# Start-up of the macaron kernel: constant loads moved to the ScalarE queue, and the first half's gating moved ahead of the first feed-forward block

A Trainium2 kernel in raw Bass, reviewed for correctness before it was run.

## The reference

~~~python
import numpy as np
import jax
import jax.numpy as jnp
def _softmax(x, axis=-1):
    return jax.nn.softmax(x, axis=axis)
def _gelu(x):
    return jax.nn.gelu(x, approximate=True)
def _silu(x):
    return jax.nn.silu(x)
def _sigmoid(x):
    return jax.nn.sigmoid(x)
def _layernorm(x, axis=-1, eps=1e-05):
    m = jnp.mean(x, axis=axis, keepdims=True)
    v = jnp.var(x, axis=axis, keepdims=True)
    return (x - m) / jnp.sqrt(v + eps)
def _scatter_add(tgt, idx, src, axis=0):
    return tgt.at[idx].add(src)
def _segment_sum(src, seg, n):
    return jax.ops.segment_sum(src, seg, n)
kernel_name = 'mk_macaron_d1_jaxref_r8_086dac'
def setup_inputs(seed: int=0):
    np.random.seed(seed)
    _w = jnp.asarray
    def _L0_attn_setup():
        import math
        import jax, jax.numpy as jnp
        import numpy as np
        NHEAD = 16
        HEAD_DIM = 64
        D_MODEL = 128
        B, T = (2, 512)
        def _cosformer(x, Wq, bq, Wk, bk, Wv, bv, Wo, bo):
            Bsz, Tlen, _ = x.shape
            H, dh = (NHEAD, HEAD_DIM)
            Q = (x @ Wq + bq).reshape(Bsz, Tlen, H, dh)
            K = (x @ Wk + bk).reshape(Bsz, Tlen, H, dh)
            V = (x @ Wv + bv).reshape(Bsz, Tlen, H, dh)
            Qp = jax.nn.relu(Q)
            Kp = jax.nn.relu(K)
            angles = math.pi / (2.0 * Tlen) * jnp.arange(Tlen, dtype=jnp.float32)
            cosw = jnp.cos(angles)[None, :, None, None]
            sinw = jnp.sin(angles)[None, :, None, None]
            Qc, Qs = (Qp * cosw, Qp * sinw)
            Kc, Ks = (Kp * cosw, Kp * sinw)
            tm = lambda a: jnp.moveaxis(a, 1, 0)
            Qc, Qs, Kc, Ks, Vt = (tm(Qc), tm(Qs), tm(Kc), tm(Ks), tm(V))
            S0 = jnp.zeros((Bsz, H, dh, dh), dtype=x.dtype)
            z0 = jnp.zeros((Bsz, H, dh), dtype=x.dtype)
            def step(carry, inp):
                S_cos, S_sin, z_cos, z_sin = carry
                qc, qs, kc, ks_, v = inp
                S_cos = S_cos + kc[..., :, None] * v[..., None, :]
                S_sin = S_sin + ks_[..., :, None] * v[..., None, :]
                z_cos = z_cos + kc
                z_sin = z_sin + ks_
                num = jnp.einsum('bhi,bhij->bhj', qc, S_cos) + jnp.einsum('bhi,bhij->bhj', qs, S_sin)
                den = jnp.sum(qc * z_cos + qs * z_sin, axis=-1)
                den = jnp.maximum(den, 1e-06)[..., None]
                return ((S_cos, S_sin, z_cos, z_sin), num / den)
            _, out = jax.lax.scan(step, (S0, S0, z0, z0), (Qc, Qs, Kc, Ks, Vt))
            out = jnp.moveaxis(out, 0, 1).reshape(Bsz, Tlen, H * dh)
            return out @ Wo + bo
        key = jax.random.key(seed)
        ks = jax.random.split(key, 9)
        HD = NHEAD * HEAD_DIM
        s_in = 1.0 / math.sqrt(D_MODEL)
        s_out = 1.0 / math.sqrt(HD)
        return {'x': jax.random.normal(ks[0], (B, T, D_MODEL), dtype=jnp.float32), 'Wq': jax.random.normal(ks[1], (D_MODEL, HD), dtype=jnp.float32) * s_in, 'bq': jnp.zeros((HD,), dtype=jnp.float32), 'Wk': jax.random.normal(ks[2], (D_MODEL, HD), dtype=jnp.float32) * s_in, 'bk': jnp.zeros((HD,), dtype=jnp.float32), 'Wv': jax.random.normal(ks[3], (D_MODEL, HD), dtype=jnp.float32) * s_in, 'bv': jnp.zeros((HD,), dtype=jnp.float32), 'Wo': jax.random.normal(ks[4], (HD, D_MODEL), dtype=jnp.float32) * s_out, 'bo': jnp.zeros((D_MODEL,), dtype=jnp.float32)}
    _L0_attn_in = _L0_attn_setup()
    def _L0_ffn_setup():
        import jax, jax.numpy as jnp
        import numpy as np
        B, S, H, E, K, I = (4, 256, 128, 8, 2, 512)
        GATE_EPS = 1e-06
        LN_EPS = 1e-05
        key = jax.random.key(seed)
        k0, k1, k2, k3 = jax.random.split(key, 4)
        x = jax.random.normal(k0, (B, S, H), jnp.float32)
        gate_w = jax.random.normal(k1, (E, H), jnp.float32) * np.float32(np.sqrt(2.0 / (H + E)))
        expert_bias = jnp.zeros((E,), jnp.float32)
        w_up = jax.random.normal(k2, (E, I, H), jnp.float32) * np.float32(np.sqrt(2.0 / (H + I)))
        w_down = jax.random.normal(k3, (E, H, I), jnp.float32) * np.float32(np.sqrt(2.0 / (H + I)))
        return {'x': x, 'gate_w': gate_w, 'expert_bias': expert_bias, 'w_up': w_up, 'w_down': w_down}
    _L0_ffn_in = _L0_ffn_setup()
    _d = {'L0_attn_x': _L0_attn_in['x'], 'L0_attn_Wq': _L0_attn_in['Wq'], 'L0_attn_bq': _L0_attn_in['bq'], 'L0_attn_Wk': _L0_attn_in['Wk'], 'L0_attn_bk': _L0_attn_in['bk'], 'L0_attn_Wv': _L0_attn_in['Wv'], 'L0_attn_bv': _L0_attn_in['bv'], 'L0_attn_Wo': _L0_attn_in['Wo'], 'L0_attn_bo': _L0_attn_in['bo'], 'L0_ffn_gate_w': _L0_ffn_in['gate_w'], 'L0_ffn_expert_bias': _L0_ffn_in['expert_bias'], 'L0_ffn_w_up': _L0_ffn_in['w_up'], 'L0_ffn_w_down': _L0_ffn_in['w_down']}
    _x0 = _d['L0_attn_x']
    _d['L0_attn_x'] = jax.random.normal(jax.random.fold_in(jax.random.key(seed), 1), (4, 1024, 128), dtype=_x0.dtype)
    del _x0
    return _d
def reference(L0_attn_x, L0_attn_Wq, L0_attn_bq, L0_attn_Wk, L0_attn_bk, L0_attn_Wv, L0_attn_bv, L0_attn_Wo, L0_attn_bo, L0_ffn_gate_w, L0_ffn_expert_bias, L0_ffn_w_up, L0_ffn_w_down):
    def _L0_attn_ref(x, Wq, bq, Wk, bk, Wv, bv, Wo, bo):
        import math
        import jax, jax.numpy as jnp
        import numpy as np
        NHEAD = 16
        HEAD_DIM = 64
        D_MODEL = 128
        B, T = (2, 512)
        def _cosformer(x, Wq, bq, Wk, bk, Wv, bv, Wo, bo):
            Bsz, Tlen, _ = x.shape
            H, dh = (NHEAD, HEAD_DIM)
            Q = (x @ Wq + bq).reshape(Bsz, Tlen, H, dh)
            K = (x @ Wk + bk).reshape(Bsz, Tlen, H, dh)
            V = (x @ Wv + bv).reshape(Bsz, Tlen, H, dh)
            Qp = jax.nn.relu(Q)
            Kp = jax.nn.relu(K)
            angles = math.pi / (2.0 * Tlen) * jnp.arange(Tlen, dtype=jnp.float32)
            cosw = jnp.cos(angles)[None, :, None, None]
            sinw = jnp.sin(angles)[None, :, None, None]
            Qc, Qs = (Qp * cosw, Qp * sinw)
            Kc, Ks = (Kp * cosw, Kp * sinw)
            tm = lambda a: jnp.moveaxis(a, 1, 0)
            Qc, Qs, Kc, Ks, Vt = (tm(Qc), tm(Qs), tm(Kc), tm(Ks), tm(V))
            S0 = jnp.zeros((Bsz, H, dh, dh), dtype=x.dtype)
            z0 = jnp.zeros((Bsz, H, dh), dtype=x.dtype)
            def step(carry, inp):
                S_cos, S_sin, z_cos, z_sin = carry
                qc, qs, kc, ks_, v = inp
                S_cos = S_cos + kc[..., :, None] * v[..., None, :]
                S_sin = S_sin + ks_[..., :, None] * v[..., None, :]
                z_cos = z_cos + kc
                z_sin = z_sin + ks_
                num = jnp.einsum('bhi,bhij->bhj', qc, S_cos) + jnp.einsum('bhi,bhij->bhj', qs, S_sin)
                den = jnp.sum(qc * z_cos + qs * z_sin, axis=-1)
                den = jnp.maximum(den, 1e-06)[..., None]
                return ((S_cos, S_sin, z_cos, z_sin), num / den)
            _, out = jax.lax.scan(step, (S0, S0, z0, z0), (Qc, Qs, Kc, Ks, Vt))
            out = jnp.moveaxis(out, 0, 1).reshape(Bsz, Tlen, H * dh)
            return out @ Wo + bo
        return _cosformer(x, Wq, bq, Wk, bk, Wv, bv, Wo, bo)
    def _L0_ffn_ref(x, gate_w, expert_bias, w_up, w_down):
        import jax, jax.numpy as jnp
        import numpy as np
        B, S, H, E, K, I = (4, 256, 128, 8, 2, 512)
        GATE_EPS = 1e-06
        LN_EPS = 1e-05
        logits = jnp.einsum('bsh,eh->bse', x, gate_w) + expert_bias
        weights = jax.nn.softmax(logits, axis=-1)
        top_w, top_i = jax.lax.top_k(weights, K)
        top_w = top_w / (jnp.sum(top_w, axis=-1, keepdims=True) + GATE_EPS)
        sparse_w = jnp.sum(jax.nn.one_hot(top_i, E, dtype=weights.dtype) * top_w[..., None], axis=-2)
        out = jnp.zeros_like(x)
        for e in range(E):
            h = jax.nn.gelu(jnp.einsum('bsh,ih->bsi', x, w_up[e]), approximate=False)
            y = jnp.einsum('bsi,hi->bsh', h, w_down[e])
            out = out + sparse_w[..., e:e + 1] * y
        mu = jnp.mean(out, axis=-1, keepdims=True)
        var = jnp.mean(jnp.square(out - mu), axis=-1, keepdims=True)
        out = (out - mu) * jax.lax.rsqrt(var + LN_EPS)
        return out + x
    x = L0_attn_x
    x = x + 0.5 * _L0_ffn_ref(_layernorm(x, axis=-1), L0_ffn_gate_w, L0_ffn_expert_bias, L0_ffn_w_up, L0_ffn_w_down)
    x = x + _L0_attn_ref(_layernorm(x, axis=-1), L0_attn_Wq, L0_attn_bq, L0_attn_Wk, L0_attn_bk, L0_attn_Wv, L0_attn_bv, L0_attn_Wo, L0_attn_bo)
    x = x + 0.5 * _L0_ffn_ref(_layernorm(x, axis=-1), L0_ffn_gate_w, L0_ffn_expert_bias, L0_ffn_w_up, L0_ffn_w_down)
    return x
_drawn_inputs = setup_inputs
def setup_inputs(seed=0):
    import zlib
    import numpy as np
    out = dict(_drawn_inputs(seed))
    spreads = {'L0_attn_bq': (0.0, 0.1),
     'L0_attn_bk': (0.0, 0.1),
     'L0_attn_bv': (0.0, 0.1),
     'L0_attn_bo': (0.0, 0.1),
     'L0_ffn_expert_bias': (0.0, 0.1)}
    factors = {}
    for name, (base, spread) in spreads.items():
        noise = np.random.default_rng([zlib.crc32(name.encode()), seed]).standard_normal(out[name].shape)
        drawn = base * np.exp(spread * noise) if base else spread * noise
        out[name] = jnp.asarray(drawn.astype(out[name].dtype))
    for name, factor in factors.items():
        out[name] = (out[name] * factor).astype(out[name].dtype)
    return out
~~~

## The kernel before

This version passed the check below.

Parts that the change does not touch are left out, as marked.

~~~python
from contextlib import ExitStack
import numpy as np
import concourse.bass as bass
from concourse import mybir
P = 128
B, T, D = 4, 1024, 128
NTOK = B * T
NTILE = NTOK // P
TPB = 4
BLK = TPB * P
NBLK = NTOK // BLK
E, I, TOPK = 8, 512, 2
CH = I // P
PAIR = 2
NP = CH // PAIR
NPB = E * NP
H, DH = 16, 64
HD = H * DH
NHP = HD // P
VZ = DH + 1
UPB = T // BLK
LN_EPS, GATE_EPS, DEN_EPS = 1e-5, 1e-6, 1e-6
# ... lines 23 to 25 left out
ALU = mybir.AluOpType
ACT = mybir.ActivationFunctionType
AX_X = mybir.AxisListType.X
RMAX = bass.bass_isa.ReduceOp.max
CORE = 2.0 ** -23
ONE = 2.0 ** 14
FEATURE = 2.0 ** -19
BIAS_ONE = 2.0 ** 11
XSCALE = 4096.0
W_UP, W_DOWN, W_QKV, W_OUT = range(4)
def constants():
# ... lines 37 to 39 left out
    trig_rows = np.concatenate([np.tile(cos, (DH, 1)), np.tile(sin, (DH, 1))], 0)
# ... lines 41 to 48 left out
    return {
        "c_trig_rows": trig_rows,
        "c_trig_cols": trig_cols * f(FEATURE),
        "c_decay": decay * f(CORE),
        "c_ident": np.eye(P, dtype=f),
        "c_pick": pick.reshape(SPLIT3 * E, E * P),
        "c_rank": np.tile(np.arange(E, 0, -1, dtype=f), (P, 1)),
    }
def at_least(eng, sem, value):
    if isinstance(value, int) and value <= 0:
        return
    eng.wait_ge(sem, value)
def build(nc, d):
    with ExitStack() as ctx:
        def sb(name, shape, dt=F32):
            return ctx.enter_context(nc.sbuf_tensor(name, shape, dt))
        def sem(name):
            return ctx.enter_context(nc.semaphore(name))
# ... lines 67 to 75 left out
        wo_hi, wo_lo = sb("wo_hi", [P, NHP, D], F16), sb("wo_lo", [P, NHP, D], F16)
        gate_sb = sb("gate_sb", [P, E])
        gbias = sb("gbias", [P, E])
        bq_sb = sb("bq_sb", [P, H])
# ... lines 80 to 83 left out
        decay = sb("decay", [P, P])
        ident = sb("ident", [P, P])
        ident_h = sb("ident_h", [P, P], F16)
        ident_b = sb("ident_b", [P, P], BF16)
        pick = sb("pick", [P, E, P], BF16)
        rank = sb("rank", [P, E])
        largest = sb("largest", [P, 9])
        largest_all = sb("largest_all", [P, 9])
# ... lines 92 to 143 left out
        first_xT32 = [take(BLK) for _ in range(NBLK)]
        pick32 = take(E * P)[0:SPLIT3 * E, :]
        take = carve(arena_b)
        wb_sb = [take(BLK) for _ in range(2)]
# ... lines 148 to 153 left out
        q_hi, q_lo = take(2 * BLK, F16), take(2 * BLK, F16)
        k_trig = take(TPB * 2 * P)
        bias_rows = take(2 * HD, F16).rearrange("p (j f) -> p j f", j=2)[0:2]
        take = carve(arena_b)
        q_relu = [take(BLK) for _ in range(2)]
        k_relu = take(BLK)
        probs = take(2 * BLK)
        probs_hi, probs_lo = take(2 * BLK, F16), take(2 * BLK, F16)
        take = carve(arena_c)
        k_hi, k_lo = take(TPB * 2 * P, F16), take(TPB * 2 * P, F16)
        v_hi, v_lo = (take(TPB * 2 * VZ, F16).rearrange("p (c h f) -> p (c h) f", c=TPB, h=2) for _ in range(2))
        o32 = take(BLK).rearrange("p (c h f) -> p c h f", c=TPB, h=2)
        o_hi, o_lo = take(BLK, F16), take(BLK, F16)
        oT = take(2 * BLK, F16)
        s_pref = take(TPB * 2 * VZ)
        s_hi, s_lo = take(TPB * 2 * VZ, F16), take(TPB * 2 * VZ, F16)
        s_run = take(NHP * 2 * VZ).rearrange("p (n h f) -> p n h f", n=NHP, h=2)
        den = take(2 * TPB).rearrange("p (h c) -> p h c", h=2)
        rden = take(2 * TPB).rearrange("p (h c) -> p h c", h=2)
        bank = [ctx.enter_context(nc.psum_tensor(f"bank{i}", [P, 2, BLK], F32)) for i in range(4)]
        ps_first = [bank[n // 2][:, n % 2, :] for n in range(NBLK)]
        ps_pre = [bank[0], bank[1]]
        ps_y = [bank[2][:, 0, :], bank[2][:, 1, :]]
        ps_wb = bank[3][:, 0, :]
        ps_tr = bank[3][:, 1, :]
        ps_so = bank[0]
        ps_st = bank[1]
        ps_pj = [bank[2][:, 0, :], bank[2][:, 1, :]]
        ps_op = bank[3][:, 0, :]
        in_x = [sem("in_x0"), sem("in_x1")]
        in_up, in_dn, in_att = sem("in_up"), sem("in_dn"), sem("in_att")
        in_gate = sem("in_gate")
        in_const, in_tab = sem("in_const"), sem("in_tab")
        out_done = sem("out_done")
        zeroed = sem("zeroed")
        const_ready = sem("const_ready")
        first_stats, first_mean, first_var, first_rstd, first_norm, first_tr, first_hi, first_lo = (
            sem(f"first_{n}") for n in "stats mean var rstd norm tr hi lo".split())
        max_part, max_all = sem("max_part"), sem("max_all")
        scale_step = sem("scale_step")
        scale_ready = sem("scale_ready")
        split_hi = sem("split_hi")
        w_up_ready, w_dn_ready, w_att_ready = sem("w_up_ready"), sem("w_dn_ready"), sem("w_att_ready")
        arena_free = sem("arena_free")
        ln_read, ln_mean, ln_var, ln_rstd, ln_norm = (sem(f"ln_{n}") for n in "read mean var rstd norm".split())
        ln_tr, ln_copied, ln_hi, ln_lo = (sem(n) for n in ("ln_tr", "ln_copied", "ln_hi", "ln_lo"))
        gate_mm, gate_read = sem("gate_mm"), sem("gate_read")
        gate_step, gate_exp, gate_in = sem("gate_step"), sem("gate_exp"), sem("gate_in")
        sw_split, sw_tr, sw_copied = sem("sw_split"), sem("sw_tr"), sem("sw_copied")
        def ffn_sems(k):
            names = ("up_done gelu_done hi_act hi_dve lo_done down_done wb_mm wb_copied y_used "
                     "acc_done acc_tr fin_st fin_ag fin_var fin_rstd fin_z fin_sum fin_x").split()
            return {n: sem(f"{n}{k}") for n in names}
        ffn = [ffn_sems(0), ffn_sems(1)]
        names = ("pq_done pk_done pv_done q_evac q_trig_done q_hi_done q_lo_done k_trig_done k_hi_done "
                 "k_lo_done v_hi_done v_lo_done sc_done probs_done probs_hi_done probs_lo_done st_done st_step "
                 "s_ready s_hi_done s_lo_done o_done den_step o32_done o_hi_done o_lo_done otr_done "
                 "ot_copied op_done att_sum att_x s_zero").split()
        a = {n: sem(n) for n in names}
        passed = sem("passed")
        def give(eng, *sems):
            for s in sems:
                eng.sem_inc(s, 1)
        def wait_apart(eng, sem, value):
            eng.wait_ge(sem, value)
            eng.sem_inc(passed, 1)
        block = ctx.enter_context(nc.Block())
# ... lines 221 to 230 left out
        HALF = NTILE // 2
        TPI = 8
        def first_ln_stats(v, half):
            v.wait_ge(in_x[half], 16)
            for t in range(half * HALF, (half + 1) * HALF):
                i = nc.vector.bn_stats(first_st6[:, t, :], x_tok[:, t, :])
            i.then_inc(first_stats, 1)
            v.wait_ge(first_stats, half + 1)
            for t in range(half * HALF, (half + 1) * HALF):
                i = nc.vector.bn_aggr(first_mv[:, t, :], first_st6[:, t, :])
            i.then_inc(first_mean, 1)
            v.wait_ge(first_mean, half + 1)
            tiles = slice(half * HALF, (half + 1) * HALF)
            nc.vector.tensor_scalar(first_var4[:, tiles], first_mv[:, tiles, 1], LN_EPS, 4.0, ALU.add, ALU.mult
                                    ).then_inc(first_var, 1)
        def first_ln_power(g, half):
            g.wait_ge(first_var, half + 1)
            tiles = slice(half * HALF, (half + 1) * HALF)
            nc.gpsimd.tensor_tensor(first_rstdh[:, tiles], first_var4[:, tiles], minus_half[:, tiles], ALU.pow
                                    ).then_inc(first_rstd, 1)
        def first_ln_apply(v, half):
            v.wait_ge(first_rstd, half + 1)
            with v.Fori(half * HALF // TPI, (half + 1) * HALF // TPI) as i:
                for t in range(TPI):
                    tile = bass.ds(i * TPI + t, 1)
                    op = nc.vector.tensor_scalar(
                        xnh[:, tile, :].rearrange("p a d -> p (a d)"), x_tok[:, tile, :].rearrange("p a d -> p (a d)"),
                        first_mv[:, tile, 0:1].rearrange("p a s -> p (a s)"), first_rstdh[:, tile],
                        ALU.subtract, ALU.mult)
                    if t % TPB == TPB - 1:
                        op.then_inc(first_norm, 1)
        def first_transpose(pe):
            pe.wait_ge(in_gate, 16 * 2)
            for n in range(NBLK):
                pe.wait_ge(first_norm, n + 1)
                for t in range(TPB):
                    i = nc.tensor.transpose(ps_first[n][:, t * P:(t + 1) * P], xnh[:, n * TPB + t, :], ident[:])
                i.then_inc(first_tr, 1)
            for n in range(NBLK):
                pe.wait_ge(first_hi, n + 1)
                for t in range(TPB):
                    i = nc.tensor.matmul(ps_first[n][:, t * E:(t + 1) * E], first_xT32[n][:, t * P:(t + 1) * P],
                                         gate_sb[:], start=True, stop=True)
                i.then_inc(gate_mm, 1)
        def first_copy(act):
            for n in range(NBLK):
                act.wait_ge(first_tr, n + 1)
                nc.scalar.activation(first_xT32[n], ps_first[n], ACT.Copy, scale=XSCALE)
                nc.scalar.activation(xT_hi[:, n * BLK:(n + 1) * BLK], ps_first[n], ACT.Copy, scale=XSCALE
                                     ).then_inc(first_hi, 1)
        def first_low(g):
            for n in range(NBLK):
                g.wait_ge(first_hi, n + 1)
                cols = slice(n * BLK, (n + 1) * BLK)
                nc.gpsimd.tensor_tensor(xT_lo[:, cols], first_xT32[n], xT_hi[:, cols], ALU.subtract
                                        ).then_inc(first_lo, 1)
        def first_logits(v):
            for n in range(NBLK):
                v.wait_ge(gate_mm, n + 1)
                read_logits(v, n, ps_first[n], 2.0 / XSCALE)
        def read_logits(v, n, ps, scale=2.0):
            nc.vector.scalar_tensor_tensor(
                logits[:, bass.ds(n * TPB, TPB), :], ps[:, 0:TPB * E].rearrange("p (t e) -> p t e", t=TPB), scale,
                gbias[:].unsqueeze(1).to_broadcast([P, TPB, E]), ALU.mult, ALU.add).then_inc(gate_read, 1)
# ... lines 295 to 314 left out
        def ln_transpose(pe, r, n):
            pe.wait_ge(ln_norm, r * NBLK + n + 1)
            for t in range(TPB):
                i = nc.tensor.transpose(ps_tr[:, t * P:(t + 1) * P], xn_new[:, t, :], ident[:])
            i.then_inc(ln_tr, 1)
        def ln_copy(act, r, n):
# ... lines 321 to 332 left out
        def gate_product(pe, r, n):
            pe.wait_ge(ln_hi, r * NBLK + n + 2)
            for t in range(TPB):
                i = nc.tensor.matmul(ps_tr[:, t * E:(t + 1) * E], xT32[:, t * P:(t + 1) * P], gate_sb[:],
                                     start=True, stop=True)
            i.then_inc(gate_mm, 1)
# ... lines 339 to 341 left out
        GATE_BLOCKS, GATE_UNITS = (2, 3), (5, 6)
        GATE_SLOTS = (0, 3, 6, 8, 10, 12)
        GATE_STEPS_OF_UNIT = (0, 2, 3, 4, 6, 7)
        assert GATE_BLOCKS[1] < NBLK // 2 <= GATE_UNITS[0]
        GATE_BEFORE = (0, 1, 3, 5, 7, 9, 11, 13, 15, 18, 20, 22)
        GATE_STEPS = 25
        def gating(v, i, j):
            tiles = slice((i % 2) * HALF, (i % 2 + 1) * HALF)
            lg, gw_, gt_, gs = logits[:, tiles, :], gw[:, tiles, :], gt[:, tiles, :], gsel[:, tiles, :]
            ranks = rank[:].unsqueeze(1).to_broadcast([P, HALF, E])
            step = [GATE_STEPS * i + GATE_BEFORE[j]]
            def then(ins):
# ... lines 354 to 393 left out
            else:
                for part in ((0,), (1, 2))[j - 10]:
# ... lines 396 to 398 left out
                    if part < SPLIT3 - 1:
                        then(last)
                if j == GATE_PIECES - 1:
                    last.then_inc(sw_split, 1)
            assert step[0] == GATE_STEPS * i + (GATE_BEFORE + (GATE_STEPS,))[j + 1], (j, step[0])
        GATE_PIECES = 12
        def gating_exp(act, i):
            tiles = slice((i % 2) * HALF, (i % 2 + 1) * HALF)
            act.wait_ge(gate_in, i + 1)
            nc.scalar.activation(gw[:, tiles, :], gt[:, tiles, :], ACT.Exp).then_inc(gate_exp, 1)
        def gating_transpose(pe, i, q, ps):
# ... lines 410 to 414 left out
            op.then_inc(sw_tr, 1)
        def gating_copy(act, i, q, ps):
            at = ((i % 2) * HALF + q * 8) * P
            act.wait_ge(sw_tr, 2 * i + q + 1)
# ... lines 419 to 421 left out
        LAG = 3
# ... lines 423 to 430 left out
        def down(pe, S, m):
            e, q = divmod(m, NP)
            for c in range(PAIR):
                w = m * PAIR + c
                hi, lo = (h[m % 4][:, c * BLK:(c + 1) * BLK] for h in (h_hi, h_lo))
                first, last = (q == 0 and c == 0), (q == NP - 1 and c == PAIR - 1)
                nc.tensor.matmul(ps_y[e % 2], wdn_hi[:, w, :], hi, start=first, stop=False)
                nc.tensor.matmul(ps_y[e % 2], wdn_hi[:, w, :], lo, start=False, stop=False)
                i = nc.tensor.matmul(ps_y[e % 2], wdn_lo[:, w, :], hi, start=False, stop=last)
            i.then_inc(S["down_done"], 1)
        def finish_transpose(pe, k, p):
            S = ffn[k]
# ... lines 443 to 445 left out
            for t in range(TPB):
                i = nc.tensor.transpose(ps_tr[:, t * P:(t + 1) * P], acc[:, t * P:(t + 1) * P], ident[:])
            i.then_inc(S["acc_tr"], 1)
        def finish_stats(v, k, p):
            S = ffn[k]
# ... lines 451 to 460 left out
        def finish_apply(v, k, p):
            S = ffn[k]
# ... lines 463 to 467 left out
        def finish_power(g, k, p):
            S = ffn[k]
            g.wait_ge(S["fin_var"], p + 1)
            nc.gpsimd.tensor_tensor(frstdh[:], fvar4[:], minus_half[:, 0:TPB], ALU.pow).then_inc(S["fin_rstd"], 1)
        def finish_sum(g, k, p):
            S = ffn[k]
# ... lines 474 to 478 left out
        def ffn_pe(pe, k):
            S = ffn[k]
# ... lines 481 to 483 left out
            else:
                pe.wait_ge(ln_lo, NBLK + 2)
            for m in range(LAG):
                if m > 1:
                    pe.wait_ge(S["gelu_done"], m - 1)
                up(pe, S, 0, m)
            if k == 0:
                for q in range(2):
                    gating_transpose(pe, 0, q, ps_wb)
                pe.wait_ge(w_dn_ready, 1)
            else:
                pe.wait_ge(a["att_sum"], NBLK + 1)
            pe.wait_ge(sw_copied, 4 * k + 2)
            with pe.Fori(0, NBLK) as n:
                for m in range(NPB):
# ... lines 499 to 502 left out
                    down(pe, S, m)
                    if m < NPB - LAG:
                        pe.wait_ge(S["gelu_done"], NPB * n + m + LAG - 1)
                        up(pe, S, n, m + LAG)
                    else:
                        with pe.If(n < NBLK - 1):
                            pe.wait_ge(S["gelu_done"], NPB * n + m + LAG - 1)
                            if m == NPB - LAG and k:
                                pe.wait_ge(ln_lo, NBLK + n + 3)
                            up(pe, S, after(n), m + LAG - NPB)
                    if m == 0:
                        with only(pe, n, GATE_BLOCKS[1] + 1):
                            pe.wait_ge(sw_copied, 4 * k + 4)
                    if m % NP == 0:
                        pe.wait_ge(S["wb_copied"], E * n + e + 1)
                        nc.tensor.matmul(ps_wb, pick[:, e, :], sw3T[:, blk_cols(n)], start=True, stop=True
                                         ).then_inc(S["wb_mm"], 1)
                    if m == 1:
                        with pe.If(n > 0):
                            finish_transpose(pe, k, before(n))
                    if m == 12 and k == 0:
                        with pe.If(n > 0):
                            pe.wait_ge(S["fin_z"], n)
                            ln_transpose(pe, 0, before(n))
                    if m == 12 and k:
                        with pe.If(n < 1):
                            ln_transpose(pe, 1, NBLK - 1)
                    if m == 14 and k:
                        with pe.If(n < 1):
                            gate_product(pe, 1, NBLK - 1)
                    if m in (14, 15):
                        with only(pe, n, GATE_BLOCKS[1]):
                            if k:
                                pe.wait_ge(S["fin_z"], GATE_BLOCKS[1])
                            else:
                                pe.wait_ge(ln_hi, GATE_BLOCKS[1] + 1)
                            gating_transpose(pe, 2 * k + 1, m - 14, ps_tr)
            if k:
                finish_transpose(pe, k, NBLK - 1)
        def ffn_act(act, k):
            S = ffn[k]
            def hidden(n, m):
                g = NPB * n + m
                act.wait_ge(S["up_done"], g + 1)
                at_least(act, S["lo_done"], g - 1)
                nc.scalar.activation(h32[m % 2], ps_pre[m % 2][:, :, :].rearrange("p c t -> p (c t)"), ACT.Gelu,
                                     scale=s_pre[:, 0:1]).then_inc(S["gelu_done"], 1)
                if m % 2 == 0:
                    act.wait_ge(S["gelu_done"], g + 1)
                    nc.scalar.activation(h_hi[m % 4], h32[m % 2], ACT.Copy, scale=s_h[:, 0:1]).then_inc(S["hi_act"], 1)
            for m in range(LAG):
                hidden(0, m)
            if k == 0:
                gating_exp(act, 0)
                for q in range(2):
                    gating_copy(act, 0, q, ps_wb)
            with act.Fori(0, NBLK) as n:
                for m in range(NPB):
                    if m < NPB - LAG:
                        hidden(n, m + LAG)
                    else:
                        with act.If(n < NBLK - 1):
                            hidden(n + 1, m + LAG - NPB)
                    if m == GATE_SLOTS[0] + 1:
                        with only(act, n, GATE_BLOCKS[0]):
                            gating_exp(act, 2 * k + 1)
                    if m in (14, 15):
                        with only(act, n, GATE_BLOCKS[1]):
                            gating_copy(act, 2 * k + 1, m - 14, ps_tr)
                    if m % NP == 0:
                        e = m // NP
                        act.wait_ge(S["y_used"], E * n + e + 1)
                        act.wait_ge(S["wb_mm"], E * n + e + 1)
                        nc.scalar.activation(wb_sb[e % 2], ps_wb, ACT.Copy, scale=s_y[:, 0:1]
                                             ).then_inc(S["wb_copied"], 1)
                    if m == 13 and k == 0:
                        with act.If(n > 0):
                            ln_copy(act, 0, before(n))
                    if m == 13 and k:
                        with act.If(n < 1):
                            ln_copy(act, 1, NBLK - 1)
        def ffn_dve(v, k):
            S = ffn[k]
            def split(n, m, credit=False):
                g = NPB * n + m
                src, hi, lo = h32[m % 2], h_hi[m % 4], h_lo[m % 4]
                if m % 2 == 0:
                    v.wait_ge(S["hi_act"], (NPB // 2) * n + m // 2 + 1)
                else:
                    v.wait_ge(S["gelu_done"], g + 1)
                    nc.vector.tensor_scalar(hi, src, s_h[:, 0:1], None, ALU.mult).then_inc(S["hi_dve"], 1)
                    v.wait_ge(S["hi_dve"], (NPB // 2) * n + m // 2 + 1)
                nc.vector.scalar_tensor_tensor(lo, src, s_h[:, 0:1], hi, ALU.mult, ALU.subtract
                                               ).then_inc(S["lo_done"], 1)
            def combine(n, e):
                v.wait_ge(S["wb_copied"], E * n + e + 2)
                if e == 0:
                    v.wait_ge(S["acc_tr"], n + 1)
                    dst = acc
                else:
                    v.wait_ge(S["acc_done"], (E - 1) * n + max(e - 2, 0) + 1)
                    dst = ytmp[e % 2]
                v.wait_ge(S["down_done"], NPB * n + NP * (e + 1))
                nc.vector.tensor_tensor(dst, ps_y[e % 2], wb_sb[e % 2], ALU.mult).then_inc(S["y_used"], 1)
            for m in range(LAG):
                split(0, m)
            if k == 0:
                for j in range(GATE_PIECES):
                    gating(v, 0, j)
            with v.Fori(0, NBLK) as n:
                for m in range(NPB):
                    for turn in range(2):
                        if (turn, m) in ATT_SETUP_SLOTS and k == 0:
                            with only(v, n, turn):
                                attention_weights(v, ATT_SETUP_SLOTS.index((turn, m)))
                    if m == 15 and k:
                        with v.If(n < 1):
                            gate_logits(v, 1, NBLK - 1)
                    if m % 2 == 1:
                        combine(n, m // NP)
                    if m < NPB - LAG:
                        split(n, m + LAG)
                    else:
                        with v.If(n < NBLK - 1):
                            split(n + 1, m + LAG - NPB)
                    if m == 2:
                        with v.If(n > 0):
                            finish_stats(v, k, before(n))
                    if m == 4:
                        with v.If(n > 0):
                            finish_apply(v, k, before(n))
                    if m == 7 and k == 0:
                        with v.If(n > 0):
                            p = before(n)
                            v.wait_ge(S["fin_x"], p + 1)
                            ln_stats(v, 0, p)
                    if m == 9 and k == 0:
                        with v.If(n > 0):
                            ln_apply(v, 0, before(n))
                    if m == 15 and k == 0:
                        with v.If(n > 0):
                            ln_low(v, 0, before(n))
                    if m in (7, 9, 14) and k:
                        with v.If(n < 1):
                            if m == 7:
                                v.wait_ge(a["att_x"], NBLK)
                            {7: ln_stats, 9: ln_apply, 14: ln_low}[m](v, 1, NBLK - 1)
                    if m in GATE_SLOTS:
                        for part, turn in enumerate(GATE_BLOCKS):
                            with only(v, n, turn):
                                gating(v, 2 * k + 1, part * len(GATE_SLOTS) + GATE_SLOTS.index(m))
            if k:
                finish_stats(v, k, NBLK - 1)
                finish_apply(v, k, NBLK - 1)
        def ffn_pool(g, k):
            S = ffn[k]
# ... lines 659 to 663 left out
            with g.Fori(0, NBLK) as n:
                for e in range(E):
                    if e == 4 and k == 0:
                        with g.If(n > 0):
                            ln_power(g, 0, before(n))
                    if e == 4 and k:
                        with g.If(n < 1):
                            ln_power(g, 1, NBLK - 1)
                    if e:
                        add(n, e)
                    if e == 3 and k == 0:
                        with g.If(n < 1):
                            reduce_largest(g, 2, 9, 2)
# ... lines 677 to 718 left out
        def attention_pe(pe):
# ... lines 720 to 735 left out
            def project_out(hp, s):
                pe.wait_ge(a["ot_copied"], s + 1)
                for c in range(TPB):
                    o_t = tuple(oT[:, part * BLK + c * P:part * BLK + (c + 1) * P] for part in range(2))
                    i = three(ps_op[:, c * P:(c + 1) * P], o_t, (wo_hi[:, hp, :], wo_lo[:, hp, :]),
                              hp == 0 and c == 0, hp == NHP - 1 and c == TPB - 1)
                i.then_inc(a["op_done"], 1)
            def step_body(n, hp):
# ... lines 744 to 831 left out
        def attention_act(act):
# ... lines 833 to 865 left out
            with act.Fori(0, B) as b:
                with act.Fori(0, UPB) as u:
                    n = b * UPB + u
                    for hp in range(NHP):
# ... lines 870 to 883 left out
                        if hp in (6, 7):
                            with only(act, n, GATE_UNITS[1] + 1):
                                gating_copy(act, 2, hp - 6, ps_tr)
                        high(o_hi, o32.rearrange("p c h f -> p (c h f)"), a["o32_done"], s + 2, a["o_hi_done"])
                        ahead(n, hp, lambda to: q_high(s + 1))
                        if hp == 0:
                            with only(act, n, GATE_UNITS[0]):
                                gating_exp(act, 2)
                        if hp == 4:
                            with act.If(n > 0):
# ... lines 894 to 897 left out
        def attention_dve(v):
# ... lines 899 to 955 left out
            def beside(n, hp):
# ... lines 957 to 969 left out
                if hp in GATE_STEPS_OF_UNIT:
                    for part, unit in enumerate(GATE_UNITS):
                        with only(v, n, unit):
                            gating(v, 2, part * len(GATE_STEPS_OF_UNIT) + GATE_STEPS_OF_UNIT.index(hp))
            nc.vector.memset(v_hi[:, :, DH:VZ], ONE)
            nc.vector.memset(v_lo[:, :, DH:VZ], 0.0).then_inc(a["s_zero"], 1)
# ... lines 976 to 1040 left out
        TINY = float(2.0 ** -99)
# ... lines 1042 to 1061 left out
        def scale_up(v):
# ... lines 1063 to 1065 left out
            nc.vector.tensor_scalar(s_h[:], rpow2[:, W_UP:W_UP + 1], 2.0 ** 7, None, ALU.mult).then_inc(scale_ready, 1)
        def scale_down(v):
            v.wait_ge(max_all, 2)
            power_of_two(v, W_DOWN, largest_all[:, 1:2])
# ... lines 1070 to 1080 left out
        ATT_SETUP_SLOTS = ((0, 0), (0, 2), (0, 4), (0, 6), (0, 10), (0, 12), (0, 14),
                           (1, 0), (1, 6), (1, 8), (1, 10), (1, 12))
        LINKS, LINKS_BEFORE = 10, (0, 0, 0, 0, 0, 16, 17, 18, 19, 20, 22, 27, 31)
        def attention_weights(v, j):
# ... lines 1085 to 1100 left out
                power_of_two(v, W_QKV, s_tmp[:, 1:2])
                power_of_two(v, W_OUT, largest_all[:, 8:9])
                link(v, nc.vector.tensor_scalar(s_feature[:], rpow2[:, W_QKV:W_QKV + 1], 2.0 ** 6, None, ALU.mult))
                link(v, nc.vector.tensor_scalar(bq_kept[:], bq_sb[:], s_feature[:, 0:1], None, ALU.mult))
                link(v, nc.vector.tensor_scalar(bkT_kept[:], bkT_sb[:], s_feature[:, 0:1], None, ALU.mult))
                link(v, nc.vector.tensor_tensor(s_eps[:], s_feature[:], s_feature[:], ALU.mult))
                link(v, nc.vector.tensor_scalar(s_eps[:], s_eps[:], DEN_EPS * CORE, 2.0 ** -100, ALU.mult, ALU.max))
                link(v, nc.vector.tensor_scalar(s_tmp[:, 1:2], pow2[:, W_OUT:W_OUT + 1], 2.0 ** -20, None, ALU.mult))
                link(v, nc.vector.tensor_tensor(s_att[:], s_tmp[:, 1:2], pow2[:, W_QKV:W_QKV + 1], ALU.mult))
            elif j < 7:
                g = j - 5
                both(wq_hi[:, :, g, :], wq_lo[:, :, g, :], raw[0].rearrange("p (h f) -> p h f", h=H), s_qkvw)
            elif j < 9:
                hi, lo = ((wk_hi, wk_lo), (wv_hi, wv_lo))[j - 7]
                both(hi[:], lo[:], raw[j - 6], s_qkvw)
            elif j == 9:
                link(v, both(wo_hi[:].rearrange("p n d -> p (n d)"), wo_lo[:].rearrange("p n d -> p (n d)"), raw[3], s_outw))
            else:
                link(v, nc.vector.tensor_tensor(part_row[:, 0:1], s_qkvw, ident[:, 1:2], ALU.mult))
                link(v, nc.vector.tensor_tensor(part_row[:, 1:2], ident[:, 0:1], ident[:, 1:2], ALU.subtract))
                i = j - 10
                bias = (bk_row, bv_row)[i]
                link(v, nc.vector.tensor_scalar(bias_part, bias[:], s_qkvw, None, ALU.mult))
                link(v, nc.vector.tensor_scalar(bias[:], bias[:], part_row[:, 0:1], None, ALU.mult))
                rows = nc.vector.scalar_tensor_tensor(bias_rows[:, i, :], bias_part[0:2, :], part_row[0:2, 1:2],
                                                      bias[0:2, :], ALU.mult, ALU.add)
                if i:
                    rows.then_inc(w_att_ready, 1)
                else:
                    link(v, rows)
            assert chain[0] == LINKS + LINKS_BEFORE[j + 1], (j, chain[0])
        small = ((pick32, d["c_pick"]), (rank[:], d["c_rank"]),
                 (gbias[:], d["gbias"].partition_broadcast(P)))
        tables = ((bk_row[:], d["bk"].partition_broadcast(P)), (bv_row[:], d["bv"].partition_broadcast(P)),
                  (bo_row[:], d["bo"].partition_broadcast(P)), (bq_sb[:], d["bq2"]), (bkT_sb[:], d["bkT"]),
                  (trig_rows[:], d["c_trig_rows"]), (trig_cols[:].rearrange("p g t -> p (g t)"), d["c_trig_cols"]),
                  (decay[:], d["c_decay"]))
        TABLES = len(tables)
        @block.sync
        def _(sp):
            x = d["x"].rearrange("(t p) d -> p t d", p=P)
            sp.dma_start(ident[:], d["c_ident"]).then_inc(in_gate, 16)
            sp.dma_start(gate_sb[:], d["gate_w"]).then_inc(in_gate, 16)
            for half in range(2):
                tiles = slice(half * HALF, (half + 1) * HALF)
                sp.dma_start(x_tok[:, tiles, :], x[:, tiles, :]).then_inc(in_x[half], 16)
            sp.dma_start(arena_a[:], d["w_up"]).then_inc(in_up, 16)
            sp.dma_start(arena_b[:], d["w_down"]).then_inc(in_dn, 16)
            for dst, src in tables:
                sp.dma_start(dst, src).then_inc(in_tab, 16)
            sp.wait_ge(w_up_ready, 1)
            for j, name in enumerate(("wq", "wk", "wv", "wo")):
                sp.dma_start(arena_a[:, j * HD:(j + 1) * HD], d[name]).then_inc(in_att, 16)
            with sp.Fori(0, NBLK) as n:
                sp.wait_ge(ffn[1]["fin_x"], n + 1)
                rows = d["out"].rearrange("(t p) d -> p t d", p=P)
                sp.dma_start(rows[:, bass.ds(n * TPB, TPB), :], x_tok[:, bass.ds(n * TPB, TPB), :]).then_inc(out_done, 16)
            sp.wait_ge(out_done, 16 * NBLK)
        @block.scalar
        def _(act):
            for dst, src in small:
                act.dma_start(dst, src).then_inc(in_const, 16)
            give(act, ln_hi, *(S["wb_copied"] for S in ffn))
            first_copy(act)
            expert_weights_high(act)
            ffn_act(act, 0)
            attention_act(act)
            ffn_act(act, 1)
        @block.gpsimd
        def _(g):
            give(g, a["s_lo_done"], a["o_lo_done"], *(S["acc_done"] for S in ffn))
            nc.gpsimd.memset(minus_half[:], -0.5)
            nc.gpsimd.memset(bias_one[:], BIAS_ONE)
            nc.gpsimd.memset(pick[:], 0.0)
            nc.gpsimd.memset(sw3[:], 0.0).then_inc(zeroed, 1)
            g.wait_ge(zeroed, 1)
            first_ln_power(g, 0)
            first_ln_power(g, 1)
            reduce_largest(g, 0, 1, 0)
            first_low(g)
            reduce_largest(g, 1, 2, 1)
            ffn_pool(g, 0)
            attention_pool(g)
            ffn_pool(g, 1)
        @block.vector
        def _(v):
            give(v, ln_lo, *(S["y_used"] for S in ffn * 2), a["s_ready"], a["o32_done"], a["att_sum"])
            first_ln_stats(v, 0)
            first_ln_stats(v, 1)
            first_ln_apply(v, 0)
            first_ln_apply(v, 1)
            v.wait_ge(in_up, 16)
            largest_of(v, 0, arena_a[:], last=True)
            scale_up(v)
            v.wait_ge(in_dn, 16)
            largest_of(v, 1, arena_b[:], last=True)
            v.wait_ge(in_gate, 16 * 2)
            v.wait_ge(in_const, 16 * len(small))
            v.wait_ge(zeroed, 1)
            nc.vector.tensor_copy(ident_h[:], ident[:])
            nc.vector.tensor_copy(ident_b[:], ident[:])
            nc.vector.tensor_copy(pick[0:SPLIT3 * E].rearrange("p e q -> p (e q)"), pick32).then_inc(const_ready, 1)
            first_logits(v)
            expert_weights_low(v, W_UP)
            scale_down(v)
            expert_weights_low(v, W_DOWN)
            assert chain[0] == LINKS
            ffn_dve(v, 0)
            attention_dve(v)
            ffn_dve(v, 1)
        @block.tensor
        def _(pe):
            give(pe, *(S["acc_tr"] for S in ffn))
            first_transpose(pe)
            pe.wait_ge(const_ready, 1)
            pe.wait_ge(gate_read, NBLK)
            ffn_pe(pe, 0)
            attention_pe(pe)
            ffn_pe(pe, 1)
_ORDER = ("x", "wq", "wk", "wv", "wo", "bq2", "bkT", "bk", "bv", "bo", "gate_w", "gbias", "w_up", "w_down")
def kernel(L0_attn_x, L0_attn_Wq, L0_attn_bq, L0_attn_Wk, L0_attn_bk, L0_attn_Wv, L0_attn_bv, L0_attn_Wo, L0_attn_bo,
           L0_ffn_gate_w, L0_ffn_expert_bias, L0_ffn_w_up, L0_ffn_w_down):
    import concourse.bacc as bacc
    from concourse.bass_utils import run_bass_kernel_spmd
    bq = np.asarray(L0_attn_bq).reshape(H, DH).T
    arrays = {
        "x": np.asarray(L0_attn_x).reshape(NTOK, D),
        "wq": L0_attn_Wq, "wk": L0_attn_Wk, "wv": L0_attn_Wv,
        "wo": np.asarray(L0_attn_Wo).reshape(NHP, P, D).transpose(1, 0, 2).reshape(P, NHP * D),
        "bq2": np.concatenate([bq, bq], 0),
        "bkT": np.asarray(L0_attn_bk).reshape(NHP, P).T,
        "bk": L0_attn_bk, "bv": L0_attn_bv, "bo": L0_attn_bo,
        "gate_w": np.asarray(L0_ffn_gate_w).T,
        "gbias": L0_ffn_expert_bias,
        "w_up": np.asarray(L0_ffn_w_up).transpose(2, 0, 1).reshape(D, E * I),
        "w_down": np.asarray(L0_ffn_w_down).reshape(E, D, CH, P).transpose(3, 0, 2, 1).reshape(P, E * CH * D),
# ... lines 1237 to 1241 left out
    d = {n: nc.dram_tensor(f"in_{n}", v.shape, mybir.dt.from_np(v.dtype), kind="ExternalInput").ap()
         for n, v in arrays.items()}
    d["out"] = nc.dram_tensor("out_x", (NTOK, D), F32, kind="ExternalOutput").ap()
# ... lines 1245 to 1248 left out
~~~

## The change

The change shortens the start-up path. The identity and the gate weights join the small constants on the ScalarE DMA queue, so the sync queue begins with the tokens, and `in_gate` goes away. The VectorE computes the `W_DOWN` scale earlier and runs the twelve gating pieces of the first half between the low halves of the two expert weights. The ScalarE does the matching exponential before `ffn_act` and slips the two gating copies in before the third `hidden` call, so the gate weights are ready when the expert loop starts.

~~~diff
--- before.py
+++ after.py
@@ -181,9 +181,8 @@
         ps_pj = [bank[2][:, 0, :], bank[2][:, 1, :]]
         ps_op = bank[3][:, 0, :]
         in_x = [sem("in_x0"), sem("in_x1")]
         in_up, in_dn, in_att = sem("in_up"), sem("in_dn"), sem("in_att")
-        in_gate = sem("in_gate")
         in_const, in_tab = sem("in_const"), sem("in_tab")
         out_done = sem("out_done")
         zeroed = sem("zeroed")
         const_ready = sem("const_ready")
@@ -259,9 +258,9 @@
                         ALU.subtract, ALU.mult)
                     if t % TPB == TPB - 1:
                         op.then_inc(first_norm, 1)
         def first_transpose(pe):
-            pe.wait_ge(in_gate, 16 * 2)
+            pe.wait_ge(in_const, 16 * len(small))
             for n in range(NBLK):
                 pe.wait_ge(first_norm, n + 1)
                 for t in range(TPB):
                     i = nc.tensor.transpose(ps_first[n][:, t * P:(t + 1) * P], xnh[:, n * TPB + t, :], ident[:])
@@ -550,13 +549,12 @@
                 if m % 2 == 0:
                     act.wait_ge(S["gelu_done"], g + 1)
                     nc.scalar.activation(h_hi[m % 4], h32[m % 2], ACT.Copy, scale=s_h[:, 0:1]).then_inc(S["hi_act"], 1)
             for m in range(LAG):
+                if m == LAG - 1 and k == 0:
+                    for q in range(2):
+                        gating_copy(act, 0, q, ps_wb)
                 hidden(0, m)
-            if k == 0:
-                gating_exp(act, 0)
-                for q in range(2):
-                    gating_copy(act, 0, q, ps_wb)
             with act.Fori(0, NBLK) as n:
                 for m in range(NPB):
                     if m < NPB - LAG:
                         hidden(n, m + LAG)
@@ -605,11 +603,8 @@
                 v.wait_ge(S["down_done"], NPB * n + NP * (e + 1))
                 nc.vector.tensor_tensor(dst, ps_y[e % 2], wb_sb[e % 2], ALU.mult).then_inc(S["y_used"], 1)
             for m in range(LAG):
                 split(0, m)
-            if k == 0:
-                for j in range(GATE_PIECES):
-                    gating(v, 0, j)
             with v.Fori(0, NBLK) as n:
                 for m in range(NPB):
                     for turn in range(2):
                         if (turn, m) in ATT_SETUP_SLOTS and k == 0:
@@ -1128,9 +1123,9 @@
                     rows.then_inc(w_att_ready, 1)
                 else:
                     link(v, rows)
             assert chain[0] == LINKS + LINKS_BEFORE[j + 1], (j, chain[0])
-        small = ((pick32, d["c_pick"]), (rank[:], d["c_rank"]),
+        small = ((ident[:], d["c_ident"]), (gate_sb[:], d["gate_w"]), (pick32, d["c_pick"]), (rank[:], d["c_rank"]),
                  (gbias[:], d["gbias"].partition_broadcast(P)))
         tables = ((bk_row[:], d["bk"].partition_broadcast(P)), (bv_row[:], d["bv"].partition_broadcast(P)),
                   (bo_row[:], d["bo"].partition_broadcast(P)), (bq_sb[:], d["bq2"]), (bkT_sb[:], d["bkT"]),
                   (trig_rows[:], d["c_trig_rows"]), (trig_cols[:].rearrange("p g t -> p (g t)"), d["c_trig_cols"]),
@@ -1138,10 +1133,8 @@
         TABLES = len(tables)
         @block.sync
         def _(sp):
             x = d["x"].rearrange("(t p) d -> p t d", p=P)
-            sp.dma_start(ident[:], d["c_ident"]).then_inc(in_gate, 16)
-            sp.dma_start(gate_sb[:], d["gate_w"]).then_inc(in_gate, 16)
             for half in range(2):
                 tiles = slice(half * HALF, (half + 1) * HALF)
                 sp.dma_start(x_tok[:, tiles, :], x[:, tiles, :]).then_inc(in_x[half], 16)
             sp.dma_start(arena_a[:], d["w_up"]).then_inc(in_up, 16)
@@ -1162,8 +1155,9 @@
                 act.dma_start(dst, src).then_inc(in_const, 16)
             give(act, ln_hi, *(S["wb_copied"] for S in ffn))
             first_copy(act)
             expert_weights_high(act)
+            gating_exp(act, 0)
             ffn_act(act, 0)
             attention_act(act)
             ffn_act(act, 1)
         @block.gpsimd
@@ -1193,17 +1187,18 @@
             largest_of(v, 0, arena_a[:], last=True)
             scale_up(v)
             v.wait_ge(in_dn, 16)
             largest_of(v, 1, arena_b[:], last=True)
-            v.wait_ge(in_gate, 16 * 2)
             v.wait_ge(in_const, 16 * len(small))
             v.wait_ge(zeroed, 1)
             nc.vector.tensor_copy(ident_h[:], ident[:])
             nc.vector.tensor_copy(ident_b[:], ident[:])
             nc.vector.tensor_copy(pick[0:SPLIT3 * E].rearrange("p e q -> p (e q)"), pick32).then_inc(const_ready, 1)
             first_logits(v)
+            scale_down(v)
             expert_weights_low(v, W_UP)
-            scale_down(v)
+            for j in range(GATE_PIECES):
+                gating(v, 0, j)
             expert_weights_low(v, W_DOWN)
             assert chain[0] == LINKS
             ffn_dve(v, 0)
             attention_dve(v)
~~~

## The check

The check is the build for the chip, then a run in the instruction-level simulator with its race detector on. The run must end, and the outputs must be finite and agree with the reference within bounds. The ways it can end:

A. it passes
B. a data race: two accesses to the same memory (SBUF, PSUM or DRAM) that nothing orders, a PSUM bank conflict among them
C. a semaphore race: a wait that different increments can meet, or an increment or clear that is not ordered with a wait and can change what the wait sees
D. deadlock or hang: instructions wait on each other for ever, whether the build finds the cycle, the simulator stops, or the run times out
E. NaN or inf turns up in an output or on the way
F. wrong values: finite, but they differ from the reference by more than the check allows
G. a read of memory that was never written or still holds another tile's data, or an access out of bounds
H. the build refuses the kernel: no space, an operand or instruction that the hardware rules do not allow, or a check of the builder such as low-precision accumulation
I. the chip stops the program with an error

## The review, before the run

**Constant loads.** `small` now has five entries, all incrementing `in_const` by 16, so `16 * len(small)` is 80. PE waits for 80 in `first_transpose`, and the VectorE waits for 80 before it copies `ident`. Both wait for the full total, so no partial count of one DMA can stand in for another. PE reads `gate_sb` after that same wait. `small` is bound before the engine blocks call the closure. Every `in_gate` use in view is removed; a use in an omitted line would fail at build, and nothing suggests one.

**Scale order.** `scale_down` needs `max_all` at 2. That comes from the Pool's second `reduce_largest`, after `first_low`, which needs `first_hi` from `first_copy`, which needs only PE's transposes. None of this depends on `expert_weights_low(v, W_UP)`, so the swap makes no cycle. `scale_down` may now write its `W_DOWN` columns while the ScalarE still uses the `W_UP` scale. The columns differ (`rpow2[:, W_UP:W_UP+1]` against index 1). The chain count is still 10 at `assert chain[0] == LINKS`.

**Logits before gating.** Formerly, `split` waits ordered the logits writes before gating through PE's `gate_read` wait. Those splits now come later. In their place stands `scale_down`, whose linked operations wait on their own `scale_step` increments after `first_logits`. A later VectorE completion covers earlier ones, as the code assumes elsewhere by incrementing only on the last instruction of a loop. The same-engine read after write therefore stays ordered, even if `gating` has no `gate_read` wait of its own.

**Gating handshake.** ScalarE order is `first_copy`, `expert_weights_high`, `gating_exp(act, 0)`. The high parts need the two scales, both issued on the VectorE before gating. VectorE's low `W_UP` part needs the high part, which precedes the exponential. Gating then raises `gate_in`, receives `gate_exp` and raises `sw_split`. No arrow points backward.

**The interleaved copies, the likeliest hang.**
- `hidden(0, 0)` and `hidden(0, 1)` need `up_done` 1 and 2. Their `lo_done` thresholds are -1 and 0, which `at_least` drops.
- PE issues `up` 0 and 1, waits for `gelu_done >= 1`, issues `up` 2, then runs the two gating transposes. That wait is met by `hidden(0, 0)`, before the ScalarE blocks on `sw_tr`.
- The transposes need `sw_split`, raised before `ffn_dve` starts, so no split is needed for it.
- The copies finish in order q = 0, 1. `hidden(0, 2)` then needs `up_done >= 3`, already issued, and `lo_done >= 1`, from `split(0, 0)`.
- `split(0, 2)` needs the second `hi_act`, from `hidden(0, 2)`. PE's `sw_copied >= 2` and `w_dn_ready` are both met. There is no cycle.

**Buffers.**
- `arena_b` keeps raw `W_DOWN` longer. Its overlay `wb_sb` is written only after `wb_mm`, which follows PE's `w_dn_ready` wait, so the low part has read the raw data.
- `arena_a` is reloaded only after `w_up_ready`, still raised by the low `W_UP` part.
- Gating arrays hold both halves and are used during attention as well, so they should not be in the phase arenas. The declarations are not shown. `sw3` is zeroed by Pool and the VectorE waits on `zeroed`.
- `ps_wb` aliases `ps_first[6]`; PE still waits for `gate_read` at `NBLK` before `ffn_pe`. The first `wb` product follows `sw_copied >= 2`.
- `ps_pre[0]` is rewritten by `up` 2 only after `gelu_done >= 1`. `h32[0]` is rewritten only after `lo_done >= 1`.

**Counts.** Each moved call runs exactly once, with the same indices: `gate_step` 25, `sw_split` 1, `sw_tr` 2, `sw_copied` 2, `gate_exp` 1. Later thresholds such as `4 * k + 4` hold.

**Numerics.** Operations and operands are unchanged; Exp then Gelu on the ScalarE costs only table loads.

The place that deserves the least trust is the gating now running on the VectorE before `expert_weights_low(v, W_DOWN)` and the splits, because it lost orderings it used to inherit and part of its body is omitted.

A 86%, B 5%, C 1%, D 4%, E 0.5%, F 1%, G 1%, H 1%, I 0.5%.

Forecast: A.

## The result

The version passed the check.

## Which parts matter

Each of these was run through the same check:

- the change without its part at lines 185 to 185 (from `in_gate = sem("in_gate")`) of the kernel before: passed the check

## Why

The version passed. The move holds because its parts fit one another in each engine's program order.

**Scale, exponential and gating.** In code order the ScalarE runs `expert_weights_high(act)`, then `gating_exp(act, 0)`, then `ffn_act(act, 0)`. The VectorE runs `scale_down(v)`, `expert_weights_low(v, W_UP)`, the gating loop, `expert_weights_low(v, W_DOWN)` and `ffn_dve(v, 0)`. Both scales are therefore issued before gating can block on the exponential.

Two slips here would probably have hung (inferred, not run; the bodies that wait are partly omitted):
- With `scale_down` after gating, the VectorE would wait in gating for `gate_exp`. The ScalarE would still stand before `gating_exp`, in `expert_weights_high`, waiting for a scale that comes later on the VectorE.
- With `gating_exp` and the copies left after the `hidden` calls, the ScalarE would wait in `hidden(0, 2)` for `lo_done >= 1`. `split(0, 0)` raises that, and it comes after gating on the VectorE. Gating would wait for an exponential that comes after `hidden(0, 2)`.

**The copies between the `hidden` calls.** PE issues `up` 0 and 1, then `pe.wait_ge(S["gelu_done"], m - 1)` with m = 2, then `up` 2, then both gating transposes. `hidden(0, 0)` meets that wait and stands before the copies on the ScalarE. The transposes need `sw_split`, raised before `ffn_dve`. After the copies, `hidden(0, 2)` needs `up_done >= 3`, already issued, and `lo_done >= 1`, from `split(0, 0)`.

Two more slips, not run:
- Copies before `hidden(0, 0)`: the ScalarE would wait on `sw_tr`, while PE, ahead of its transposes, waits for `gelu_done >= 1`, which only the later `hidden(0, 0)` raises.
- Gating left after `for m in range(LAG): split(0, m)`: `split(0, 2)` waits for `hi_act >= 2`, raised by `hidden(0, 2)`. That stands behind the copies, which wait for transposes that need gating's `sw_split`, later on the VectorE than `split(0, 2)`. So the move of the copies needs the move of gating, and the move of gating needs the move of the exponential; it does not need the move of the copies.

**Constants.** `small` has five DMAs, so both waits ask for `16 * len(small)`, which is 80, the full total. Asking for `16 * 2` on `in_const` would have been unsafe. The Trainium skill's page "DMA: Bandwidth & Descriptors" says that increments from a later DMA in flight can fill a partial count of an earlier one.

**Banks and overlays.** `ps_wb` is `bank[3][:, 0, :]`, the same storage as `ps_first[6]`. The logits are read from it first: PE has `pe.wait_ge(gate_read, NBLK)` with NBLK = 8 before `ffn_pe(pe, 0)`. The first `wb` product comes after `pe.wait_ge(sw_copied, 4 * k + 2)`, that is 2, which the two copies raise. `wb_sb` lies over raw `W_DOWN`. It is written after `wb_mm`, and PE waits for `w_dn_ready` before that product.

**The run with a part left out.** Keeping the `in_gate` declaration also passed. Nothing printed uses it any more, so this shows only that the line is inert. It says nothing about the moves.

**Not settled.** The bodies of `gating`, `gating_transpose`, `up`, `expert_weights_high` and `expert_weights_low`, and several declarations, are omitted in whole or in part. Which line orders the logits writes before the earlier gating, and which other buffers lie in `arena_b`, cannot be read off. The pass with the race detector on says that this run found no unordered access, not by which line.

## On a chip

The pass does not show that start-up is quicker on a chip. PE's first transposes now wait for all five constant loads, and the Trainium skill's DMA page says that DMAs issued from the sync and scalar queues run on the same 16 engines, so moving loads between queues saves only issue time. Nothing shown measures the change on a chip.

## The review in hindsight

The forecast was right. The deciding step was the trace of the interleaved copies: "PE issues `up` 0 and 1, waits for `gelu_done >= 1`, issues `up` 2, then runs the two gating transposes. That wait is met by `hidden(0, 0)`, before the ScalarE blocks on `sw_tr`." Together with "The transposes need `sw_split`, raised before `ffn_dve` starts" it closed the likeliest hang, with the `gelu_done` count taken from printed lines. That the transposes wait on `sw_split` is inferred, since that wait is in omitted lines.

The constants were also settled properly, by counting five increments of 16 against a wait for 80.

One thing was left unsaid. The trace took the moves together, as the code has them, which was enough for the forecast. The review did not say that copies before `hidden(0, 2)` would close a cycle had gating stayed after `split(0, 2)`, which shows how narrow the safe arrangement is. Its doubt about orderings that gating used to inherit was fair and rests on omitted lines.

## What to carry to other kernels

When a handshake is moved earlier on one engine, write each engine's waits and increments in program order and trace every wait to the increment that meets it, and check that nothing ahead of that increment depends on the wait. Moves on two engines may be safe only together, so also try the arrangement with just one of them moved. When DMAs in flight together are merged onto one semaphore, wait for the full total, because a partial count does not say which transfer has landed.
